# A change to a kernel

A Trainium2 kernel in raw Bass. Each change is traced through the code before it is run; then its result is given, and at the end why.

## The inputs

From the reference program:

~~~python
kernel_name = 'mk_adaln_d2_jaxref_r8_111f4b'
~~~

The reference program's inputs, by name, type and shape:

~~~text
L0_attn_x: float32 [8, 512, 128]
L0_attn_w_qkv: float32 [128, 384]
L0_attn_b_qkv: float32 [384]
L0_attn_w_proj: float32 [128, 128]
L0_attn_b_proj: float32 [128]
L0_ffn_W1: float32 [8, 256, 128]
L0_ffn_b1: float32 [8, 256]
L0_ffn_W2: float32 [8, 128, 256]
L0_ffn_b2: float32 [8, 128]
L0_ffn_Wg: float32 [8, 128]
L0_ffn_bg: float32 [8]
L0_c: float32 [8, 128]
L0_wmod: float32 [128, 768]
L1_attn_Wq: float32 [128, 768]
L1_attn_Wk: float32 [128, 768]
L1_attn_Wv: float32 [128, 1536]
L1_attn_Wg: float32 [128, 1536]
L1_attn_Wo: float32 [1536, 128]
L1_attn_conv_q: float32 [768, 4]
L1_attn_conv_k: float32 [768, 4]
L1_attn_conv_v: float32 [1536, 4]
L1_attn_Wgk: float32 [128, 12]
L1_attn_Wb: float32 [128, 12]
L1_attn_b_b: float32 [12]
L1_attn_A_log: float32 [12]
L1_attn_dt_bias: float32 [12]
L1_attn_g_norm_weight: float32 [128]
L1_ffn_router_w: float32 [128, 8]
L1_ffn_w1: float32 [128, 512]
L1_ffn_b1: float32 [512]
L1_ffn_w2: float32 [512, 128]
L1_ffn_b2: float32 [128]
L1_c: float32 [8, 128]
L1_wmod: float32 [128, 768]
~~~

## The kernel

This version passes the check below. Parts that the changes do not touch are left out, as marked.

~~~python
from contextlib import ExitStack
import concourse.bass as bass
from concourse import mybir
F32 = mybir.dt.float32
BF16 = mybir.dt.bfloat16
U32 = mybir.dt.uint32
ALU = mybir.AluOpType
ACT = mybir.ActivationFunctionType
AX = mybir.AxisListType
P = 128
MASKED = -1.0e30
ENTER, LEAVE = (0, 3), 4
# ... lines 13 to 19 stand in the diff
    "top_d": 1, "top_e": 1, "comb_ready": 1, "ct_ps": 1, "ct_sb": 1, "b2_ps": 1, "hid_ps": 16, "hid_sb": 16,
    "moe_ps": 8, "moe_acc": 8, "gb_ps": 1, "gb_z": 1, "gb_e": 1, "gk_ready": 1, "z_ps": 20, "tap0": 20, "taps": 20, "taps_added": 20,
    "qkv_t": 20, "vt_ps": 8, "v_tok": 8, "vd_ps": 4, "vd_ready": 4, "gm_ready": 4, "small_ps": 1, "kt_ps": 8, "qt_ps": 8, "dec_ready": 1,
    "k_sq": 8, "q_sq": 8, "k_ss": 4, "q_ss": 4, "k_norm": 4, "q_norm": 4, "beta_ready": 4, "v_scaled": 4, "kd_ready": 4, "lower_ps": 16, "l_ps": 12,
    "dt_ready": 12, "g_ps": 12, "gd_ready": 12, "qk2_ps": 12, "pt_ready": 12,
    "bm_ready": 6, "dt_scaled": 6, "pt_scaled": 12, "b_out": 512, "b_in": 64, "t_ready": 4, "t_out": 64, "t_in": 512, "x_zero": 1, "lv_ps": 64, "lv_16": 24,
    "lv_sb": 40, "ks_ps": 12, "r_ready": 12, "qs_ps": 12, "qse_ready": 12, "yd_ps": 12, "dl_ready": 12, "pd_ps": 12,
    "o_ready": 12, "su_ps": 6, "sd_ready": 3, "s_ready": 7, "gt_ps": 12, "gate_ready": 12, "osq_ready": 6,
    "ot_ready": 4, "of_ready": 4, "on_ready": 3, "og_ready": 3, "og_ps": 12, "ogt_ready": 12, "wo_ps": 4,
    "wo_done": 4, "rt_ps": 1, "rt_d": 1, "rt_e": 1, "rt_ready": 1, "f_ps": 4, "f_sb": 4, "f2_ps": 1,
}
def at(b, signal, k, ahead=0):
    return b * IN_ROW[signal.name] + ahead * IN_ROW[signal.name] + k
def wide(ap, shape):
    return ap.unsqueeze(len(ap.shape)).to_broadcast(shape)
def adaln_two_layers(nc, L0_attn_x, L0_attn_w_qkv, L0_attn_b_qkv, L0_attn_w_proj, L0_attn_b_proj, L0_ffn_W1, L0_ffn_b1,
                     L0_ffn_W2, L0_ffn_b2, L0_ffn_Wg, L0_ffn_bg, L0_c, L0_wmod, L1_attn_Wq, L1_attn_Wk, L1_attn_Wv,
                     L1_attn_Wg, L1_attn_Wo, L1_attn_conv_q, L1_attn_conv_k, L1_attn_conv_v, L1_attn_Wgk, L1_attn_Wb,
                     L1_attn_b_b, L1_attn_A_log, L1_attn_dt_bias, L1_attn_g_norm_weight, L1_ffn_router_w, L1_ffn_w1,
                     L1_ffn_b1, L1_ffn_w2, L1_ffn_b2, L1_c, L1_wmod, out):
    NB, T, D = L0_attn_x.shape
    NT = T // P
    HA, DA = 16, 8
    SA = DA ** -0.5
    PARTS = 3
    KS = PARTS * PARTS * DA
    NE, HID = L0_ffn_W1.shape[:2]
# ... lines 47 to 52 left out
    HS = [slice(0, 8, 2), slice(1, 8, 2), slice(8, 12)]
# ... lines 54 to 57 left out
    NQK, NCV = 2 * NP, 2 * NP + HD
# ... lines 59 to 63 left out
    with ExitStack() as ctx:
# ... lines 65 to 68 left out
        banks = ctx.enter_context(nc.psum_tensor("bank", [P, 8 * 512], F32))
        PS = [banks[:, 512 * i:512 * (i + 1)] for i in range(8)]
        def sig(name):
            return ctx.enter_context(nc.semaphore(name))
        ident = sb("ident", [P, P])
# ... lines 74 to 114 left out
        xn = sb("xn", [P, NT, D])
        h_pad = sb("h_pad", [P, 8 + T])
        h_t = h_pad[:, 8:8 + T]
# ... lines 118 to 122 left out
        vq = sb("vq", [P, NQK * T + NT * HD * DV])
        qk_t = vq[:, 0:NQK * T].rearrange("p (n t) -> p n t", t=T)
        v_all = vq[:, NQK * T:].rearrange("p (c h v) -> p c h v", c=NT, h=HD)
        half = HA * T // 2
        q_stack = vq[:, 0:half].bitcast(BF16).rearrange("p (h t) -> p h t", h=HA)
        k_stack = vq[:, half:2 * half].bitcast(BF16).rearrange("p (h t) -> p h t", h=HA)
        v32 = vq[:, 2 * half:2 * half + NT * HA * 32].rearrange("p (c h d) -> p c h d", c=NT, h=HA)
        o = 2 * half + NT * HA * 32
        y32 = vq[:, o:o + 4 * T].rearrange("p (g t) -> p g t", g=4)
# ... lines 132 to 146 left out
        h_0 = bm_a[:, 0:T]
# ... lines 148 to 176 left out
        acc = arena[:, 8 * HW:8 * HW + 4 * T].rearrange("p (i t) -> p i t", i=4)
        acc2 = ob_a.rearrange("p (i t) -> p i t", i=3)
        def second(n):
            return sd_a[:, 0:T] if n == NCT - 1 else acc2[:, n % 3, :]
        v_t = arena[:, 8 * HW + 4 * T:8 * HW + 8 * T].rearrange("p (i t) -> p i t", i=4)
# ... lines 182 to 186 left out
        hid = arena[:, o:o + 2 * HT * T].rearrange("p (i j t) -> p i j t", i=2, j=HT)
        o += 2 * HT * T
        moe = arena[:, o:o + T].rearrange("p (c d) -> p c d", c=NT)
        o += T
        p_t = [arena[:, a:a + 4 * 10 * P].rearrange("p (i w) -> p i w", i=4) for a in (0, 14 * HW - 4 * 10 * P)]
        qkf = sb("qkf", [P, 2, T])
        rest = sb("rest", [P, T])
        qkp = sb("qkp", [P, 2, PARTS, T], BF16)
        y_tok = arena[:, 5632:5632 + T].rearrange("p (c d) -> p c d", c=NT)
        y_t = arena[:, 6144:6144 + T]
        wide_t = arena[:, 6656:6656 + T].rearrange("p (c d) -> p c d", c=NT)
        hid1 = arena[:, 0:FT * T].rearrange("p (j t) -> p j t", j=FT)
# ... lines 199 to 207 left out
        comb_t = arena[0:NE, o:o + T]
        idx = sb("idx", [P, NT, 8], U32)
        stack_rows = [dram(n, [P, HA, T], BF16) for n in ("q_rows", "k_rows")]
        m_bounce = dram("m_bounce", [2, PARTS, HG * T], BF16)
# ... lines 212 to 227 left out
        ln_var, ln_rstd, ln_xn, ln_ps, h_ready = [sig(n) for n in ("ln_var", "ln_rstd", "ln_xn", "ln_ps", "h_ready")]
        dve_step, act_step = sig("dve_step"), sig("act_step")
        qk_ps, qk_f, qk_parts, rest_made, v_ps, v_ready = [sig(n) for n in (
            "qk_ps", "qk_f", "qk_parts", "rest_made", "v_ps", "v_ready")]
        stacks_in = [sig("stacks_in_low"), sig("stacks_in_high")]
        parts_out = [sig("parts_out_q"), sig("parts_out_k")]
        s_ps, s_max, m_parts, m_ps, m_sb, m_out = [sig(n) for n in (
            "s_ps", "s_max", "m_parts", "m_ps", "m_sb", "m_out")]
        m_in = [sig("m_in_0"), sig("m_in_1")]
        st_ps, p_ready, pv_ps, y_sb, yt_ps, y_norm, y2_ps, y2_sb, proj_ps = [sig(n) for n in (
            "st_ps", "p_ready", "pv_ps", "y_sb", "yt_ps", "y_norm", "y2_ps", "y2_sb", "proj_ps")]
        lg_ps, top_d, top_e, comb_ready, ct_ps, ct_sb, b2_ps, hid_ps, hid_sb, moe_ps, moe_acc = [sig(n) for n in (
            "lg_ps", "top_d", "top_e", "comb_ready", "ct_ps", "ct_sb", "b2_ps", "hid_ps", "hid_sb", "moe_ps", "moe_acc")]
        gb_ps, gb_z, gb_e, gk_ready = [sig(n) for n in ("gb_ps", "gb_z", "gb_e", "gk_ready")]
        z_ps, tap0, taps, taps_added, qkv_t, vt_ps, v_tok, vd_ps, vd_ready = [sig(n) for n in (
            "z_ps", "tap0", "taps", "taps_added", "qkv_t", "vt_ps", "v_tok", "vd_ps", "vd_ready")]
        gm_ready, small_ps, kt_ps, qt_ps, dec_ready, k_sq, q_sq = [sig(n) for n in (
            "gm_ready", "small_ps", "kt_ps", "qt_ps", "dec_ready", "k_sq", "q_sq")]
        k_ss, q_ss, k_norm, q_norm, beta_ready, v_scaled, kd_ready = [sig(n) for n in (
            "k_ss", "q_ss", "k_norm", "q_norm", "beta_ready", "v_scaled", "kd_ready")]
        lower_ps = sig("lower_ps")
        l_ps, dt_ready, g_ps, gd_ready, qk2_ps, pt_ready, bm_ready = [sig(n) for n in (
            "l_ps", "dt_ready", "g_ps", "gd_ready", "qk2_ps", "pt_ready", "bm_ready")]
        dt_scaled, pt_scaled = sig("dt_scaled"), sig("pt_scaled")
        b_out, b_in, t_ready, t_out, t_in = [sig(n) for n in ("b_out", "b_in", "t_ready", "t_out", "t_in")]
        x_zero, lv_ps, lv_16, lv_sb, lv_go = [sig(n) for n in ("x_zero", "lv_ps", "lv_16", "lv_sb", "lv_go")]
        ks_ps, r_ready, qs_ps, qse_ready, yd_ps, dl_ready, pd_ps, o_ready, su_ps, sd_ready, s_ready = [sig(n) for n in (
            "ks_ps", "r_ready", "qs_ps", "qse_ready", "yd_ps", "dl_ready", "pd_ps", "o_ready", "su_ps", "sd_ready", "s_ready")]
        gt_ps, gate_ready, osq_ready, ot_ready, of_ready, on_ready, og_ready, og_ps, ogt_ready, wo_ps, wo_done = [
            sig(n) for n in ("gt_ps", "gate_ready", "osq_ready", "ot_ready", "of_ready", "on_ready", "og_ready", "og_ps",
                             "ogt_ready", "wo_ps", "wo_done")]
        rt_ps, rt_d, rt_e, rt_ready, f_ps, f_sb, f2_ps = [sig(n) for n in (
            "rt_ps", "rt_d", "rt_e", "rt_ready", "f_ps", "f_sb", "f2_ps")]
        ln_bank = PS[0]
        qk_banks, v_bank = PS[0:2], PS[2]
        y2_bank, proj_bank = PS[4], PS[5]
        max_banks, y_bank, yt_bank = [PS[0], PS[7]], PS[5], PS[7]
        HALF = [(t, range(h, h + n)) for t, n in enumerate((8, 4, 2, 2)) for h in range(0, HG, n)]
        NU = len(HALF)
        UNITS = [(t, range(hs.start + HG * i, hs.stop + HG * i)) for i in range(2) for t, hs in HALF]
        def unit_banks(u):
            return [(1, 3), (3, 5)][u % 2] if u < NU else [(3, 5), (6, 8)][(u - NU) % 2]
        def unit_scores(u):
            t, hs = UNITS[u]
            a, z = unit_banks(u)
            per_bank = len(hs) // 2
            pair = banks[:, 512 * a:512 * z].rearrange("p (i w) -> p i w", i=2)
            return pair[:, :, 0:per_bank * (t + 1) * P].rearrange("p i (h w) -> p i h w", h=per_bank)
        def score_t_bank(h, i):
            return PS[(3, 4, 6)[i] if h >= HG and h % 2 == 0 else i]
        logit_bank, comb_bank, b2_bank = PS[1], PS[0], PS[1]
        rt_bank = PS[0]
        def hid_bank(n):
            return PS[2 + n % 4]
        def moe_bank(e):
            return PS[6 + e % 2]
        gb_bank = PS[1]
        LEAD_TILES = NQK + 3
        def z_slot(n):
            return n if n < LEAD_TILES else n + 1
        def z_bank(n):
            return PS[2 + z_slot(n) % 3]
        def vd_slot(c):
            return [None, LEAD_TILES, NCT + 1, NCT + 2][c]
        def vd_bank(c):
            return PS[2 + vd_slot(c) % 3] if c else PS[6]
        def vt_bank(i):
            return PS[6 + i % 2]
        dec_bank, few_banks = PS[5], [PS[0], PS[1], PS[5]]
        def k_banks(c):
            return [PS[6:8], few_banks, PS[2:4], PS[2:4]][c]
        def q_banks(c):
            return PS[0:2] if c else PS[6:8]
        def l_banks(c):
            return few_banks if c < 2 else PS[2:5]
        def g_banks(c):
            return few_banks if c < 2 else PS[0:3]
        def qk2_banks(c):
            return few_banks if c < 2 else PS[3:6]
        low_banks, high_banks, ks_banks, su_banks = PS[0:3], PS[3:6], PS[5:8], PS[6:8]
        og_banks = PS[5:8]
        def wo_bank(c):
            return [PS[6], PS[6], PS[1], PS[0]][c]
        def gate_banks(c):
            return [[PS[7], PS[6], PS[2]], [PS[7], PS[2], PS[6]], [PS[2], PS[7], PS[6]], [PS[3], PS[6], PS[7]]][c]
        def level_bank(s, g):
            return PS[s % 2 * 4 + g]
        def f_bank(j):
            return PS[6 + j % 2]
        f2_bank = PS[5]
# ... lines 318 to 391 left out
            (wv_raw[:, 0, :], L1_attn_Wv),
            (w1raw.rearrange("p (e j) d -> p e j d", j=HT), L0_ffn_W1.rearrange("e (j p) d -> p e j d", p=P)),
            (w2raw.rearrange("p (e j) m -> p e j m", j=HT), L0_ffn_W2.rearrange("e o (j m) -> o e j m", m=P)),
        ]
        first_loads = [
            (c_t[:, 0, :], L0_c.rearrange("b d -> d b")), (c_t[:, 1, :], L1_c.rearrange("b d -> d b")),
            (wmod[:, 0], L0_wmod.rearrange("p (j d) -> p j d", j=6)), (wmod[:, 1], L1_wmod.rearrange("p (j d) -> p j d", j=6)),
            (wqkv[:, :], L0_attn_w_qkv), (bqk[:, :], L0_attn_b_qkv[0:2 * D].rearrange("(s m) -> m s", s=2)),
            (bv[:, :], L0_attn_b_qkv[2 * D:3 * D].partition_broadcast(P)),
        ]
        FIRST_LOADS, CONSTS = 16 * len(first_loads), 16 * len(const_loads)
        NW = NE * HT
        ctx.enter_context(nc.allow_non_contiguous_dma("small constants, and blocks that change partitions"))
        block = ctx.enter_context(nc.Block())
        @block.tensor
        def _(pe):
            mm, tr = nc.tensor.matmul, nc.tensor.transpose
            pe.wait_ge(first_in, FIRST_LOADS)
            pe.wait_ge(silu_c, 1)
            pe.wait_ge(masks_made, 1)
            for i, (l, j) in enumerate([(l, j) for l in range(2) for j in (0, 1, 3, 4)]):
                mm(PS[0][:, i * NB:(i + 1) * NB], wmod[:, l, j, :], c_t[:, l, :], start=True, stop=True)
            for l in range(2):
                last = mm(PS[1][0:NB, l * 2 * D:(l + 1) * 2 * D].rearrange("b (j d) -> b j d", j=2), c_t[:, l, :],
                          wmod[:, l, 2::3, :], start=True, stop=True)
            last.then_inc(prologue_ps, 1)
            def keep_warm(bank, n):
# ... lines 419 to 432 stand in the diff
                    mm(qk_banks[i][:, :], wqkv[:, i * D:(i + 1) * D], h_0, start=True, stop=True).then_inc(qk_ps, 1)
                for t in range(NT):
                    last = mm(v_bank[:, t * D:(t + 1) * D], h_0[:, t * P:(t + 1) * P], wqkv[:, 2 * D:3 * D], start=True, stop=True)
                last.then_inc(v_ps, 1)
            def scores(b, ahead, u):
                t, hs = UNITS[u]
                if u == 0:
                    pe.wait_ge(stacks_in[0], at(b, stacks_in[0], 32, ahead))
                    pe.wait_ge(v_ready, at(b, v_ready, 1, ahead))
                elif u == NU:
                    pe.wait_ge(stacks_in[1], at(b, stacks_in[1], 32, ahead))
                    pe.wait_ge(s_max, at(b, s_max, NU - 1, ahead))
                elif u != 1 and u != NU + 1:
                    pe.wait_ge(s_max, at(b, s_max, u - 1, ahead))
                e = (t + 1) * P
                per_bank = len(hs) // 2
                for i in range(2):
                    ps = PS[unit_banks(u)[0] + i][:, 0:per_bank * e].rearrange("p (h w) -> p h w", h=per_bank)
                    for j in range(per_bank):
                        h = hs[per_bank * i + j]
                        mm(ps[:, j, :], q_stack[:, h, t * P:e], k_stack[:, h, 0:e], start=(j == 0), stop=False)
                    last = mm(ps[:, :, t * P:e], ident_bf[:, :], mask_q[:, 0:per_bank, :], start=False, stop=True)
                last.then_inc(s_ps, 1)
            def move_maxima(b, ahead, i):
                pe.wait_ge(m_parts, at(b, m_parts, i + 1, ahead))
                tr(max_banks[i][0:MR, 0:P // 2].bitcast(BF16), mparts[:, i, :, :].rearrange("p n m -> p (n m)"), ident_bf[:, :]).then_inc(m_ps, 1)
            enter_norm(0, 0)
            enter_qkv(0, 0)
            pe.wait_ge(consts_in, CONSTS)
            pe.wait_ge(v_ready, 1)
            for i in range(2 * NW):
                n = i // 4
                if i % 4 == 0 and n >= 6:
                    pe.wait_ge(weights_turned, n - 6 + 1)
                raw = w1raw if i < NW else w2raw
                last = tr(PS[2 + n % 6][:, i % 4 * P:(i % 4 + 1) * P], raw[:, i % NW, :], ident[:, :])
                if i % 4 == 3:
                    last.then_inc(prologue_ps, 1)
            pe.wait_ge(weights_turned, 2 * NW // 4)
            for u in range(NU):
                scores(0, 0, u)
            move_maxima(0, 0, 0)
            with pe.Fori(0, NB) as b:
                lowers = [0]
                def layer_norm(k):
                    bank, n = {1: (7, 22), 2: (5, 24), LEAVE: (7, 2)}[k]
# ... lines 479 to 485 stand in the diff
                def scores_t(h):
                    if h % HG == 0:
                        pe.wait_ge(m_in[h // HG], at(b, m_in[h // HG], 16))
                    for i, lot in enumerate(([0], [1], [2, 3])):
                        ps, c0 = score_t_bank(h, i), 0
                        if h > HG:
                            pe.wait_ge(p_ready, at(b, p_ready, 3 * (h - 2) + i + 1))
                        elif h == HG:
                            pe.wait_ge(s_max, at(b, s_max, 2 * NU))
                        elif h:
                            pe.wait_ge(p_ready, at(b, p_ready, 3 * (h - 1) + i + 1))
                        for j in lot:
                            n = T - j * P
                            mm(ps[:, c0:c0 + n], k_stack[:, h, j * P:(j + 1) * P], q_stack[:, h, j * P:T],
                               start=(c0 == 0), stop=False)
                            c0 += n
                        diagonal = ps[:, 0:P] if len(lot) == 1 else ps[:, :].rearrange("p (j w) -> p j w", j=2)[:, :, 0:P]
                        fill = mask_k[:, 0, :] if len(lot) == 1 else mask_k[:, 0:2, :]
                        mm(diagonal, ident_bf[:, :], fill, start=False, stop=True).then_inc(st_ps, 1)
                def weigh(g):
                    if g:
                        pe.wait_ge(y_sb, at(b, y_sb, g))
                    else:
                        pe.wait_ge(v_pads, at(b, v_pads, 1))
                        pe.wait_ge(x_done, at(b, x_done, 1))
                    c0 = 0
                    for j in range(NT):
                        if j < 3:
                            pe.wait_ge(p_ready, at(b, p_ready, 12 * g + 10 + j))
                        n = T - j * P
                        for i in range(4):
                            last = mm(y_bank[32 * i:32 * i + 32, j * P:T], v32[:, j, 4 * g + i, :], p_t[g % 2][:, i, c0:c0 + n],
# ... lines 518 to 520 left out
                def turn(g):
# ... lines 522 to 526 left out
                    for t in range(NT):
                        last = tr(yt_bank[:, t * P:(t + 1) * P], y32[:, g, t * P:(t + 1) * P], ident[:, :])
# ... lines 529 to 557 left out
                for t in range(NT):
                    last = tr(ps[:, t * P:(t + 1) * P], y_tok[:, t, :], ident[:, :])
# ... lines 560 to 592 left out
                for t in range(NT):
                    last = tr(ps[0:NE, t * P:(t + 1) * P], comb[:, t, :], ident[:, :])
# ... lines 595 to 610 left out
                def to_tokens(n):
# ... lines 612 to 618 left out
                    for t in range(NT):
                        last = tr(ps[:, t * P:(t + 1) * P], v_t[:, n % 4, t * P:(t + 1) * P], ident[:, :])
# ... lines 621 to 657 left out
                def to_rows(c, first, done, banks):
                    for i, lot in enumerate((range(0, 4), range(4, NP))):
                        if first == 0 and c < 2:
                            pe.wait_ge(k_sq, at(b, k_sq, 2 * c + i + 1))
                        for j in lot:
                            last = tr(banks[i][:, j % 4 * P:(j % 4 + 1) * P], qk_t[:, first + j, c * P:(c + 1) * P], ident[:, :])
# ... lines 664 to 690 left out
                def key_row(g, j):
                    h = range(HD)[HS[g]][j]
                    return h, slice(DK * (h % 2), DK * (h % 2) + DK)
                def key_products(c, banks, with_first, done, ready):
                    sl = slice(c * P, (c + 1) * P)
# ... lines 696 to 718 left out
                def levels(c):
# ... lines 720 to 731 left out
                    for s in range(8):
                        keep_warm(3, {3: 4, 4: 2, 6: 2}.get(s, 0))
                        for g in range(NL):
# ... lines 735 to 747 left out
                            for j in range(LH):
# ... lines 749 to 756 left out
                                for q in (0, DK) if s != 4 else (0,):
                                    r = slice(q, q + DK)
                                    up, low = slice(q, q + 32), slice(q + 32, q + DK)
# ... lines 760 to 782 left out
                    if c == 0:
                        gate_group(c, 1)
                        pe.wait_ge(gd_ready, at(b, gd_ready, NG * (c + 3)))
                        gate_group(c, 2)
                    elif c + 1 < NT:
                        if c == 1:
                            pe.wait_ge(gd_ready, at(b, gd_ready, NG * (c + 3)))
                        gate_group(c, 1)
                        pe.wait_ge(wo_done, at(b, wo_done, c))
                        gate_group(c, 2)
                    else:
                        pe.wait_ge(gate_ready, at(b, gate_ready, NG * c))
                        gate_group(c, 1)
                        gate_group(c, 2)
                def gate_group(c, g):
                    mm(gate_banks(c)[g][:, :], h_t[:, c * P:(c + 1) * P], wgate[:, g * 512:(g + 1) * 512], start=True, stop=True).then_inc(gt_ps, 1)
                def state_products(c, first, done, banks):
                    sl = slice(c * P, (c + 1) * P)
                    for n, (g, j) in enumerate(BY_ROWS):
                        if n == LOWER_FROM:
                            pe.wait_ge(lower_ps, lower())
                        h, rows = key_row(g, j)
                        last = mm(banks[g][:, j * P:(j + 1) * P], qk_t[rows, first + h // 2, sl], state[rows, h // 2, :], start=True, stop=True)
                        if n == UPPER_DONE:
                            last.then_inc(lower_ps, 1)
                        if n == LAST[g]:
                            last.then_inc(done, 1)
# ... lines 810 to 816 stand in the diff
                    else:
                        pe.wait_ge(gate_ready, at(b, gate_ready, NG * (c if c + 1 < NT else NT)))
                    state_products(c, NP, ks_ps, ks_banks)
                def query_part(c):
                    if c + 2 < NT:
                        pe.wait_ge(q_sq, at(b, q_sq, 2 * (c + 3)))
                        pe.wait_ge(dt_ready, at(b, dt_ready, NG * (c + 3)))
                    elif c + 1 == NT:
                        pe.wait_ge(qk_f, at(b, qk_f, 2, 1))
                        pe.wait_ge(v_ready, at(b, v_ready, 1, 1))
                    state_products(c, 0, qs_ps, low_banks)
                def unknowns(c):
                    for g in range(NG):
                        if g == 0 and c == 0:
                            pe.wait_ge(x_zero, at(b, x_zero, 1))
                        if g < 2 and c + 2 < NT:
                            pe.wait_ge(dt_ready, at(b, dt_ready, NG * (c + 2) + g + 2))
                        pe.wait_ge(r_ready, at(b, r_ready, NG * c + g + 1))
                        ps = high_banks[g]
                        for j, h in enumerate(range(HD)[HS[g]]):
                            last = mm(ps[:, j * P:(j + 1) * P], xw[:, h, :], rb[:, h, :], start=True, stop=True)
                        last.then_inc(yd_ps, 1)
                def outputs(c):
                    if c + 1 < NT:
                        pe.wait_ge(kd_ready, at(b, kd_ready, c + 1))
                        for i, lot in enumerate((range(0, 4), range(4, NP))):
                            pe.wait_ge(dl_ready, at(b, dl_ready, NG * c + (2 if i == 0 else 3)))
# ... lines 844 to 859 left out
                def turn_out(c):
                    if c + 1 < NT:
                        pe.wait_ge(og_ready, at(b, og_ready, c + 1))
                    for g in range(NG):
# ... lines 864 to 868 left out
                        for j in range(GH):
                            last = tr(ps[:, j * P:(j + 1) * P], og[:, GH * g + j, :], ident[:, :])
# ... lines 871 to 912 left out
        def _(dve):
# ... lines 914 to 928 left out
            ps4 = PS[0][:, 0:8 * NB].rearrange("p (n k b) -> p n k b", k=2, b=NB)
            V.tensor_copy(mod4[:, :, 0, 0:NB], ps4[:, :, 0, :])
            then(V.tensor_scalar(mod4[:, :, 1, 0:NB], ps4[:, :, 1, :], 1.0, None, ALU.add))
            V.tensor_copy(mod_t[:, :, NB:NB + 1], mod_t[:, :, 0:1])
            then(V.tensor_copy(g_tmp, PS[1][0:NB, :]))
            def make_gates():
# ... lines 935 to 937 left out
                V.scalar_tensor_tensor(g_rows, g_tmp, -1.0, g_rows, ALU.add, ALU.mult).then_inc(gates_made, 1)
            def turn_weights():
                for n in range(2 * NW // 4):
                    dve.wait_ge(prologue_ps, n + 2)
                    dst = w1t if n < NW // 4 else w2t
                    V.tensor_copy(dst[:, n % (NW // 4) * 4:n % (NW // 4) * 4 + 4, :],
                                  PS[2 + n % 6][:, :].rearrange("p (n m) -> p n m", m=P)).then_inc(weights_turned, 1)
                dve.wait_ge(consts_in, CONSTS)
                dve.wait_ge(act_pro, 1)
                V.tensor_scalar(neg_a[:, :], neg_a[:, :], -1.0, None, ALU.mult)
                then(V.tensor_scalar(wo[:, :, :], wo[:, :, :], gnorm[:, 0:1], None, ALU.mult))
            row, steps = [0], [0]
            def step():
                steps[0] += 1
                return at(row[0], dve_step, steps[0])
            def statistics(b, k, src):
                for t in range(NT):
                    last = V.bn_stats(st[:, t, :], src[:, t, :])
                last.then_inc(dve_step, 1)
                dve.wait_ge(dve_step, step())
                V.tensor_tensor(mv[:, 0, :], st[:, :, 1], st[:, :, 4], ALU.add)
                V.tensor_tensor(mv[:, 2, :], st[:, :, 2], st[:, :, 5], ALU.add)
                V.tensor_tensor(mv[:, 1, :], st[:, :, 1], st[:, :, 4], ALU.subtract).then_inc(dve_step, 1)
                dve.wait_ge(dve_step, step())
                V.tensor_scalar(mv[:, 0, :], mv[:, 0, :], 0.5, None, ALU.mult)
                V.scalar_tensor_tensor(mv[:, 1, :], mv[:, 1, :], D / 4.0, mv[:, 1, :], ALU.mult, ALU.mult).then_inc(dve_step, 1)
                dve.wait_ge(dve_step, step())
                V.tensor_tensor(mv[:, 1, :], mv[:, 1, :], mv[:, 2, :], ALU.add).then_inc(ln_var, 1)
            def normalise(b, k, src):
# ... lines 967 to 976 stand in the diff
                dve.wait_ge(dve_step, step())
                statistics(b, ENTER[ahead], xin)
            def enter_norm(b, ahead):
                normalise(b, ENTER[ahead], xin)
            def enter_h(b, ahead):
                modulate(b, ENTER[ahead], h_0, mod_0[:, :])
            def enter_qkv(b, ahead):
                dve.wait_ge(v_ps, at(b, v_ps, 1, ahead))
                V.tensor_tensor(v32[:, :, :, 0:DA], v_bank[:, :].rearrange("p (c h d) -> p c h d", c=NT, h=HA),
                                bv[:, :].rearrange("p (h d) -> p h d", h=HA).unsqueeze(1).to_broadcast([P, NT, HA, DA]), ALU.add).then_inc(v_ready, 1)
            def row_max(b, ahead, u):
                t, hs = UNITS[u]
                dve.wait_ge(s_ps, at(b, s_ps, u + 1, ahead))
                dst = mx[:, hs.start:hs.stop, t].rearrange("p (i h) -> p i h", i=2)
                V.reduce_max(dst, unit_scores(u), AX.X).then_inc(s_max, 1)
            def split_maxima(b, ahead, i):
                m = mx[:, HG * i:HG * (i + 1), :].rearrange("p h c -> p (h c)")
                dve.wait_ge(s_max, at(b, s_max, NU * (i + 1), ahead))
                V.tensor_scalar(mparts[:, i, 0, :], m, -1.0, None, ALU.mult).then_inc(dve_step, 1)
                dve.wait_ge(dve_step, step())
                V.scalar_tensor_tensor(mrest[:, :], m, -1.0, mparts[:, i, 0, :], ALU.mult, ALU.subtract).then_inc(dve_step, 1)
                dve.wait_ge(dve_step, step())
                V.tensor_copy(mparts[:, i, 1, :], mrest[:, :]).then_inc(dve_step, 1)
                dve.wait_ge(dve_step, step())
                V.tensor_tensor(mparts[:, i, 2, :], mrest[:, :], mparts[:, i, 1, :], ALU.subtract).then_inc(m_parts, 1)
            enter_stats(0, 0)
            enter_norm(0, 0)
# ... lines 1004 to 1011 left out
            with dve.Fori(0, NB) as b:
# ... lines 1013 to 1039 left out
                V.tensor_tensor(xs[:, :, :], xin[:, :, :], wide_t, ALU.add).then_inc(xin_free, 1)
# ... lines 1041 to 1048 left out
                V.tensor_tensor(logits, raw, bgate[:, :].unsqueeze(1).to_broadcast([P, NT, NE]), ALU.add).then_inc(dve_step, 1)
# ... lines 1050 to 1063 left out
                V.tensor_scalar(diff, ex, 1.0, None, ALU.add).then_inc(dve_step, 1)
# ... lines 1065 to 1074 left out
                V.tensor_tensor(comb[:, :, :], comb[:, :, :], com2, ALU.add).then_inc(comb_ready, 1)
# ... lines 1076 to 1079 left out
                for e in range(NE):
# ... lines 1081 to 1083 left out
                    for t in range(NT):
                        last = V.scalar_tensor_tensor(moe[:, t, :], moe_bank(e)[:, t * D:(t + 1) * D], comb[:, t, e:e + 1],
                                                      moe[:, t, :], ALU.mult, ALU.add)
# ... lines 1087 to 1090 left out
                V.tensor_tensor(xs[:, :, :], xs[:, :, :], moe, ALU.add).then_inc(dve_step, 1)
# ... lines 1092 to 1101 left out
                V.tensor_tensor(zb, ps[:, :, 1, :], over_tiles(beta_bias), ALU.add)
                V.tensor_tensor(z, ps[:, :, 0, :], over_tiles(dt_bias), ALU.add).then_inc(dve_step, 1)
# ... lines 1104 to 1106 left out
                V.scalar_tensor_tensor(z, z, 0.0, ln1, ALU.max, ALU.add).then_inc(dve_step, 1)
                dve.wait_ge(dve_step, step())
                V.tensor_tensor(gk[:, :, :], z, over_tiles(neg_a), ALU.mult)
                V.tensor_scalar(zb, zb, 1.0, None, ALU.add).then_inc(dve_step, 1)
                dve.wait_ge(dve_step, step())
                V.reciprocal(beta[:, :, :], zb).then_inc(gk_ready, 1)
                def convolve(i):
                    for n in lots(tap_stops)[i]:
                        dve.wait_ge(tap0, at(b, tap0, n + 1))
                        ps, a = z_bank(n), acc[:, n % 4, :]
                        for k in (2, 3):
                            ins = V.scalar_tensor_tensor(a[:, k:T], ps[:, 0:T - k], conv[:, n, 3 - k:4 - k], a[:, k:T], ALU.mult, ALU.add)
# ... lines 1119 to 1151 left out
                def subst(c):
# ... lines 1153 to 1159 left out
                    for i in range(1, BS):
# ... lines 1161 to 1163 left out
                        V.tensor_reduce(blk_t[:, i * BS:i * BS + i], tmp, AX.X, ALU.add, negate=True).then_inc(dve_step, 1)
                        dve.wait_ge(dve_step, step())
                    V.tensor_copy(blk_x[:, :].rearrange("p (c k) -> p c k", k=BS), cols).then_inc(t_ready, 1)
                def levels(c):
                    dve.wait_ge(t_in, at(b, t_in, 16 * NBK * (c + 1)))
                    for s in range(3):
                        for g in range(NL):
                            hs = slice(LH * g, LH * (g + 1))
# ... lines 1172 to 1187 left out
                def differences(c):
                    dve.wait_ge(v_scaled, at(b, v_scaled, c + 1))
                    for g in range(NG):
                        dve.wait_ge(ks_ps, at(b, ks_ps, NG * c + g + 1))
                        ps = ks_banks[g]
                        for j, h in enumerate(range(HD)[HS[g]]):
                            ins = V.scalar_tensor_tensor(rb[:, h, :], ps[:, j * P:(j + 1) * P], neg_dec[:, c, h:h + 1], v_all[:, c, h, :], ALU.mult, ALU.add)
                        ins.then_inc(r_ready, 1)
                def outputs(c):
                    if c + 1 < NT:
                        dve.wait_ge(sd_ready, at(b, sd_ready, c + 1))
                        for i in range(2):
# ... lines 1200 to 1202 left out
                            ns = slice(4 * i, min(4 * i + 4, NP))
                            n = ns.stop - ns.start
                            V.tensor_tensor(state[:, ns, :], su_banks[i][:, 0:n * DV].rearrange("p (n v) -> p n v", n=n), sdec[:, ns, :], ALU.add).then_inc(s_ready, 1)
                    for g, hs in enumerate(HS):
# ... lines 1207 to 1210 left out
                        V.tensor_tensor(ob[:, hs, :], low_banks[g][:, :].rearrange("p (h t) -> p h t", h=GH), qse[:, hs, :], ALU.add).then_inc(o_ready, 1)
# ... lines 1212 to 1244 left out
                def project(c):
# ... lines 1246 to 1248 left out
                    V.tensor_tensor(xs[:, c, :], xs[:, c, :], wide_x(c), ALU.add).then_inc(wo_done, 1)
                def wide_x(c):
                    return xn[:, c, :]
# ... lines 1252 to 1282 left out
                V.tensor_tensor(tot, p2[:, :, 0], p2[:, :, 1], ALU.add).then_inc(dve_step, 1)
# ... lines 1284 to 1288 left out
                V.tensor_tensor(tot, p2[:, :, 0], p2[:, :, 1], ALU.add).then_inc(rt_ready, 1)
                dve.wait_ge(rt_ready, at(b, rt_ready, 1))
                dve.wait_ge(b2_gated, at(b, b2_gated, 1))
                for t in range(NT):
                    last = V.scalar_tensor_tensor(xs[:, t, :], gated[:, 1, :], tot[:, t:t + 1], xs[:, t, :], ALU.mult, ALU.add)
# ... lines 1294 to 1299 left out
                for t in range(NT):
                    last = V.scalar_tensor_tensor(xn[:, t, :], f2_bank[:, t * D:(t + 1) * D], tot[:, t:t + 1], gates[:, 3, :], ALU.mult, ALU.mult)
                last.then_inc(dve_step, 1)
                dve.wait_ge(dve_step, step())
                V.tensor_tensor(xs[:, :, :], xs[:, :, :], xn[:, :, :], ALU.add).then_inc(x_done, 1)
        @block.scalar
        def _(act):
# ... lines 1307 to 1310 left out
            n = (P - KS) * HA * T // P
            act.dma_start(flat(stack_rows[0][KS:P]).rearrange("(p w) -> p w", p=P), zero_src[:, 0:n]).then_inc(spare_rows, 16)
            n = (P - KS - PARTS) * HA * T // P
# ... lines 1314 to 1319 left out
            def step():
                steps[0] += 1
                return at(row[0], act_step, steps[0])
            def deviation(b, k):
                act.wait_ge(ln_var, at(b, ln_var, k + 1))
                A.activation(lnv[:, :], mv[:, 1, :], ACT.Ln, scale=1.0 / D, bias=eps5[:, 0:1]).then_inc(act_step, 1)
                act.wait_ge(act_step, step())
                A.activation(rstd[:, :], lnv[:, :], ACT.Exp, scale=-0.5).then_inc(ln_rstd, 1)
            def enter_stats(b, ahead):
                deviation(b, ENTER[ahead])
# ... lines 1330 to 1348 left out
            with act.Fori(0, NB) as b:
# ... lines 1350 to 1356 left out
                for h in range(HA):
# ... lines 1358 to 1360 left out
                    for i, n in enumerate((T, T - P, T - 2 * P + P)):
# ... lines 1362 to 1386 left out
                A.activation(az, az, ACT.Exp).then_inc(act_step, 1)
                act.wait_ge(act_step, step())
                A.activation(ln1, az, ACT.Ln, bias=ones[:, 0:1]).then_inc(gb_e, 1)
                def first_tap(n):
# ... lines 1391 to 1394 left out
                    A.activation(second(n)[:, 0:T - 1], z_bank(n)[:, 0:T - 1], ACT.Identity, scale=conv[:, n, 2:3]).then_inc(tap0, 1)
                def silu(n):
# ... lines 1397 to 1399 left out
                    dst = qk_t[:, n, :] if n < NQK else v_t[:, n % 4, :]
                    A.activation(dst, acc[:, n % 4, :], ACT.Silu).then_inc(qkv_t, 1)
# ... lines 1402 to 1452 left out
                def key_scale(c):
                    act.wait_ge(k_ss, at(b, k_ss, c + 1))
                    A.activation(ssq[:, c, HD:2 * HD], ssq[:, c, HD:2 * HD], ACT.Ln, bias=eps6[:, 0:1]).then_inc(act_step, 1)
                    act.wait_ge(act_step, step())
                    A.activation(rn[:, c, HD:2 * HD], ssq[:, c, HD:2 * HD], ACT.Exp, scale=0.5).then_inc(act_step, 1)
                    act.wait_ge(act_step, step())
                    A.activation(ssq[:, c, HD:2 * HD], ssq[:, c, HD:2 * HD], ACT.Exp, scale=-1.0).then_inc(k_norm, 1)
                def query_scale(c):
                    act.wait_ge(q_ss, at(b, q_ss, c + 1))
                    A.activation(ssq[:, c, 0:HD], ssq[:, c, 0:HD], ACT.Ln, bias=eps6[:, 0:1]).then_inc(act_step, 1)
                    act.wait_ge(act_step, step())
# ... lines 1464 to 1470 left out
                def levels(c):
                    lower = [(slice(32, 64), slice(0, 32)), (slice(96, P), slice(64, 96))]
                    for s in range(3, 8):
                        for g in range(NL):
                            hs = slice(LH * g, LH * (g + 1))
# ... lines 1476 to 1514 left out
                def rms(c):
                    act.wait_ge(ot_ready, at(b, ot_ready, c + 1))
                    A.activation(fac[:, 0, :], fac[:, 0, :], ACT.Ln, scale=1.0 / DV, bias=eps5[:, 0:1]).then_inc(act_step, 1)
                    act.wait_ge(act_step, step())
# ... lines 1519 to 1541 left out
        def _(pool):
# ... lines 1543 to 1551 left out
            G.memset(ident[:, :], 0.0)
# ... lines 1553 to 1566 left out
            keep(ident[:, :], [[-1, P]], 0, 1, 1.0, ALU.not_equal)
# ... lines 1568 to 1577 left out
            def parts(b, ahead, i):
# ... lines 1579 to 1581 left out
                f, one = qkf[:, i, :], ones[:, 0:1].to_broadcast([P, T])
# ... lines 1583 to 1587 left out
                pool.wait_ge(qk_parts, at(b, qk_parts, PARTS * i + 2, ahead))
                G.tensor_tensor(rest[:, :], rest[:, :], qkp[:, i, 1, :], ALU.subtract).then_inc(rest_made, 1)
                pool.wait_ge(rest_made, at(b, rest_made, 2 * i + 2, ahead))
                G.tensor_tensor(qkp[:, i, 2, :], rest[:, :], one, ALU.mult).then_inc(qk_parts, 1)
                pool.wait_ge(qk_parts, at(b, qk_parts, PARTS * i + 3, ahead))
            def enter_q(b, ahead):
                parts(b, ahead, 0)
            def enter_k(b, ahead):
                parts(b, ahead, 1)
            def enter_qkv(b, ahead):
                if ahead:
                    pool.wait_ge(r_ready, at(b, r_ready, NG * (NT - 1)))
                else:
                    pool.wait_ge(x_done, at(b, x_done, 1))
                pad = v_pad[:, :].unsqueeze(1).unsqueeze(1).to_broadcast([P, NT, HA, 32 - DA])
                G.tensor_tensor(v32[:, :, :, DA:32], pad, pad, ALU.mult).then_inc(v_pads, 1)
            enter_q(0, 0)
            enter_k(0, 0)
            enter_qkv(0, 0)
            pool.wait_ge(consts_in, CONSTS)
            per_tap = tap_rows.rearrange("p (n k) -> p k n", k=4)
            values = wv_raw[:, 0, (HD - VD) * DV:HD * DV]
            for k in range(1, 4):
                G.tensor_tensor(wv_raw[:, 1, (k - 1) * VD * DV:k * VD * DV], values, per_tap[:, 3 - k, :], ALU.mult)
            G.tensor_tensor(values, values, per_tap[:, 3, :], ALU.mult).then_inc(wv_made, 1)
            with pool.Fori(0, NB) as b:
                pool.wait_ge(gates_in, at(b, gates_in, 16))
# ... lines 1615 to 1621 stand in the diff
                        pool.wait_ge(taps, at(b, taps, n + 1))
                        G.tensor_tensor(acc[:, n % 4, 1:T], acc[:, n % 4, 1:T], second(n)[:, 0:T - 1], ALU.add).then_inc(taps_added, 1)
                def mask(c):
                    if c == 0:
                        pool.wait_ge(gk_ready, at(b, gk_ready, 1))
                    else:
                        pool.wait_ge(l_ps, at(b, l_ps, NG * c))
                    G.tensor_tensor(gm[:, :, :], upto[:, :].unsqueeze(1).to_broadcast([P, HD, P]), wide(gk[:, c, :], [P, HD, P]), ALU.mult).then_inc(gm_ready, 1)
                def scale_decays(c):
                    pool.wait_ge(beta_ready, at(b, beta_ready, c + 1))
                    for g in range(NG):
                        hs = slice(GH * g, GH * (g + 1))
                        pool.wait_ge(dt_ready, at(b, dt_ready, NG * c + g + 1))
                        G.tensor_tensor(dt[:, hs, :], dt[:, hs, :], wide(beta[:, c, hs], [P, GH, P]), ALU.mult).then_inc(dt_scaled, 1)
                def gram(c):
                    for g, hs in enumerate(HS):
                        pool.wait_ge(gd_ready, at(b, gd_ready, NG * c + g + 1))
                        if g == 0:
                            pool.wait_ge(beta_ready, at(b, beta_ready, c + 1))
                        G.tensor_tensor(bms[c % 2][:, hs, :], bms[c % 2][:, hs, :], wide(beta[:, c, hs], [P, GH, P]), ALU.mult).then_inc(bm_ready, 1)
                def gate_keys(c):
                    pool.wait_ge(beta_ready, at(b, beta_ready, c + 1))
                    pool.wait_ge(dec_ready, at(b, dec_ready, 1))
                    pool.wait_ge(k_sq, at(b, k_sq, 2 * (c + 1)))
                    if c >= 2:
                        pool.wait_ge(su_ps, at(b, su_ps, 2 * (c - 1)))
# ... lines 1648 to 1680 left out
        def _(sp):
# ... lines 1682 to 1684 left out
            def enter_parts(b, ahead):
# ... lines 1686 to 1695 left out
                for i in range(2):
                    for stack, source, out in zip((q_stack, k_stack), stack_rows, parts_out):
                        if i == 0:
                            sp.wait_ge(out, at(b, out, IN_ROW[out.name], ahead))
                        hs = slice(8 * i, 8 * i + 8)
                        sp.dma_start(stack[:, hs, :], source[:, hs, :]).then_inc(stacks_in[i], 16)
            def maxima(b, ahead, i):
# ... lines 1703 to 1705 left out
                sp.dma_start(q_stack[KS:KS + PARTS, HG * i:HG * (i + 1), :], m_bounce[i].rearrange("p (h t) -> p h t", t=T)).then_inc(m_in[i], 16)
            for dst, src in first_loads[0:4]:
                sp.dma_start(dst, src).then_inc(first_in, 16)
            tokens(0, 0)
            for dst, src in first_loads[4:]:
                sp.dma_start(dst, src).then_inc(first_in, 16)
            for dst, src in const_loads:
                sp.dma_start(dst, src).then_inc(consts_in, 16)
# ... lines 1714 to 1720 left out
            with sp.Fori(0, NB) as b:
# ... lines 1722 to 1734 left out
                for c in range(NT):
# ... lines 1736 to 1739 left out
                    for q in range(NBK):
                        r = slice(BS * q, BS * (q + 1))
# ... lines 1742 to 1747 left out
                    for q in range(NBK):
                        r, d = slice(BS * q, BS * (q + 1)), slice(BS * q % DK, BS * q % DK + BS)
# ... lines 1750 to 1778 left out
~~~

## The check

Each version is built for the chip and then run in the instruction-level simulator with its race detector on. The run must end, and the outputs must be finite and agree with the reference within bounds. A version can fail by a data race, a semaphore race, a deadlock, NaN or inf, wrong values, a read of memory that it has not written, or a refusal by the build. The simulator fills memory that was never written with NaN and refuses most reads of bytes that still belong to an earlier tile. The race detector takes semaphore waits and drains, with what follows from them, as order. Queue order serves between TensorE's matmuls and transposes, except in the row-tile case below; on another engine it does not order a compute instruction's write after an earlier compute instruction's read, whatever the distance. It also counts as data races, when nothing orders them, two engines on one PSUM bank and 32-partition quadrant, reads included; two matmuls from different row tiles of one tiling mode into one bank and quadrant; and two Pool instructions in which different Q7 cores both read or both write the same 16 partitions, the cores being counted from each operand's start partition. A wait on an engine's compute instruction covers its earlier compute instructions. Most reads of SBUF or PSUM bytes last written under another tensor's name are refused, padding included.

## Change 1, to the kernel above

~~~diff
--- before.py
+++ after.py
@@ -13,7 +13,7 @@
 EXP_LN = "natural_log_exp_and_others"
 IN_ROW = {
     "x_in": 16, "b2_gated": 1, "bp_gated": 1, "x_biased": 1, "w_in": 32, "wc_in": 64, "gates_in": 16, "v_pads": 1, "xin_free": 1, "x_done": 1, "out_sent": 16,
-    "ln_var": 4, "ln_rstd": 4, "ln_xn": 4, "ln_ps": 4, "h_ready": 4, "dve_step": 215, "act_step": 21, "pool_step": 0,
+    "ln_var": 4, "ln_rstd": 4, "ln_xn": 8, "ln_ps": 8, "h_ready": 8, "dve_step": 215, "act_step": 21, "pool_step": 0,
     "qk_ps": 2, "qk_f": 2, "qk_parts": 6, "rest_made": 4, "v_ps": 1, "v_ready": 1, "parts_out_q": 144, "parts_out_k": 144, "stacks_in_low": 32, "stacks_in_high": 32, "s_ps": 22,
     "s_max": 22, "m_parts": 2, "m_ps": 2, "m_sb": 2, "m_out": 32, "m_in_0": 16, "m_in_1": 16, "st_ps": 48,
     "p_ready": 48, "pv_ps": 4, "y_sb": 4, "yt_ps": 4, "y_norm": 4, "y2_ps": 1, "y2_sb": 1, "proj_ps": 1, "lg_ps": 1,
@@ -419,14 +419,16 @@
                 for _ in range(n):
                     mm(PS[bank][:, :], ident_bf[:, :], mask_k[:, :, :].rearrange("p h w -> p (h w)"), start=True, stop=True)
             def transpose_norm(b, k):
-                pe.wait_ge(ln_xn, at(b, ln_xn, k + 1))
                 for t in range(NT):
+                    if t % 2 == 0:
+                        pe.wait_ge(ln_xn, at(b, ln_xn, 2 * k + t // 2 + 1))
                     last = tr(ln_bank[:, t * P:(t + 1) * P], xn[:, t, :], ident[:, :])
-                last.then_inc(ln_ps, 1)
+                    if t % 2:
+                        last.then_inc(ln_ps, 1)
             def enter_norm(b, ahead):
                 transpose_norm(b, ENTER[ahead])
             def enter_qkv(b, ahead):
-                pe.wait_ge(h_ready, at(b, h_ready, ENTER[ahead] + 1))
+                pe.wait_ge(h_ready, at(b, h_ready, 2 * ENTER[ahead] + 2))
                 if ahead:
                     pe.wait_ge(gate_ready, at(b, gate_ready, NG * (NT - 1)))
                 for i in range(2):
@@ -479,7 +481,7 @@
                     keep_warm(bank, n)
                     transpose_norm(b, k)
                     keep_warm(bank, 4)
-                    pe.wait_ge(h_ready, at(b, h_ready, k + 1))
+                    pe.wait_ge(h_ready, at(b, h_ready, 2 * k + 2))
                 def lower():
                     lowers[0] += 1
                     return at(b, lower_ps, lowers[0])
@@ -810,7 +812,7 @@
                 def key_part(c):
                     pe.wait_ge(s_ready, at(b, s_ready, 2 * c + 1))
                     if c + 1 == NT:
-                        pe.wait_ge(h_ready, at(b, h_ready, ENTER[1] + 1))
+                        pe.wait_ge(h_ready, at(b, h_ready, 2 * ENTER[1] + 2))
                     pe.wait_ge(lv_sb, at(b, lv_sb, L_SB * (c + 1)))
                     if c == 0:
                         pe.wait_ge(v_tok, at(b, v_tok, NTOK))
@@ -967,10 +969,13 @@
                 dve.wait_ge(ln_rstd, at(b, ln_rstd, k + 1))
                 for t in range(NT):
                     last = V.tensor_scalar(xn[:, t, :], src[:, t, :], mv[:, 0, t:t + 1], rstd[:, t:t + 1], ALU.subtract, ALU.mult)
-                last.then_inc(ln_xn, 1)
+                    if t % 2:
+                        last.then_inc(ln_xn, 1)
             def modulate(b, k, dst, mod):
-                dve.wait_ge(ln_ps, at(b, ln_ps, k + 1))
-                V.tensor_scalar(dst, ln_bank[:, :], mod[:, 1:2], mod[:, 0:1], ALU.mult, ALU.add).then_inc(h_ready, 1)
+                for i in range(2):
+                    half = slice(T // 2 * i, T // 2 * (i + 1))
+                    dve.wait_ge(ln_ps, at(b, ln_ps, 2 * k + i + 1))
+                    V.tensor_scalar(dst[:, half], ln_bank[:, half], mod[:, 1:2], mod[:, 0:1], ALU.mult, ALU.add).then_inc(h_ready, 1)
             def enter_stats(b, ahead):
                 dve.wait_ge(x_in, at(b, x_in, 16, ahead))
                 V.tensor_copy(mod_0[:, :], mod_t[:, 0:2, bass.ds(b + ahead, 1)].rearrange("p n a -> p (n a)")).then_inc(dve_step, 1)
@@ -1615,7 +1620,7 @@
                 G.tensor_tensor(gated[:, 1, :], b2f[:, :], gates[:, 3, :], ALU.mult).then_inc(b2_gated, 1)
                 G.tensor_tensor(gated[:, 0, :], bproj[:, :], gates[:, 0, :], ALU.mult).then_inc(bp_gated, 1)
                 pool.wait_ge(bp_gated, at(b, bp_gated, 1))
-                pool.wait_ge(ln_xn, at(b, ln_xn, 1))
+                pool.wait_ge(ln_xn, at(b, ln_xn, 2))
                 G.tensor_tensor(xin[:, :, :], xin[:, :, :], gated[:, 0, :].unsqueeze(1).to_broadcast([P, NT, D]), ALU.add).then_inc(x_biased, 1)
                 def convolve(i):
                     for n in lots(add_stops)[i]:
~~~

### Trace

1. The hunks in order.
 - `IN_ROW`: `ln_xn`, `ln_ps`, `h_ready` go from 4 to 8 per row.
 - PE `transpose_norm`: the wait on `ln_xn` moves inside the loop, at t = 0 and t = 2, and `ln_ps` is incremented at t = 1 and t = 3. It writes `ln_bank` (PS[0]) and reads `xn`.
 - PE `enter_qkv`, `layer_norm`, `key_part`: the `h_ready` targets become 2k+2.
 - DVE `normalise`: `ln_xn` is incremented at t = 1 and t = 3.
 - DVE `modulate`: one `tensor_scalar` over 512 columns becomes two over 256, each with its own `ln_ps` wait and `h_ready` increment.
 - Pool: `ln_xn` target 1 becomes 2.

2. Counts. `normalise` makes two increments of `ln_xn` per call, `transpose_norm` two of `ln_ps`, and `modulate` two of `h_ready`. NT is 4, because `ln_bank` holds NT*P columns and is read whole against T columns of one 512-column bank. The calls are k = 0 before the loop, then k = 1, 2, `ENTER[1]` = 3 and `LEAVE` = 4 in each row. Row 0 ends at 2*(1+4) = 10. Row 1 with k = 1 has base 8, so its targets are 8 + 2*1 + 1 = 11 and 12, which are the next two increments. A row adds 8, equal to the new constants. The counts close.

3. Can a wait be too early or unreachable? `enter_qkv` with ahead = 0 waits for `h_ready` 2, after both halves of k = 0. With ahead = 1 it waits for 2*3+2 = 8, and k = 3 supplies the seventh and eighth. `key_part` uses the same 8. `layer_norm(1)` waits for 4, both halves of k = 1. Pool in row 0 waits for `ln_xn` 2, which is the end of the k = 0 normalise, so its in-place add to `xin` follows all four reads of `src`. In row 1 it waits for 10, the end of k = 4 in row 0, which is later than the entering norm. These close.

4. Is there a cycle? For k = 0, DVE increments `ln_xn` to 1 and then 2 without waiting on PE in between. PE passes its t = 0 wait at 1, transposes tiles 0 and 1, sets `ln_ps` to 1, passes its t = 2 wait at 2, transposes tiles 2 and 3, and sets `ln_ps` to 2. DVE passes 1 and then 2 and raises `h_ready` to 2, and PE leaves `enter_qkv`'s wait. No step waits on a later one, so no deadlock appears.

5. The `xn` buffer. PE reads `xn[:, 0:2, :]` while DVE may still write `xn[:, 2:4, :]`. These are different bytes in SBUF, which has no bank rule of PSUM's kind. The wait at t = 0 covers the DVE writes of t = 0 and t = 1, since the increment sits on t = 1 and a wait on an engine's compute instruction covers its earlier compute instructions. The wait at t = 2 covers the rest. Closed.

6. The `ln_bank` accesses within one norm. `ln_bank = PS[0]` is `banks[:, 0:512]` in F32, 2048 bytes per partition, exactly one bank. Tiles 0 and 1 take columns 0 to 255, and tiles 2 and 3 take columns 256 to 511. Every transpose and every `modulate` half spans the 128 partitions, so all four quadrants.
 The question: what orders DVE's read of columns 0 to 255 against PE's write of columns 256 to 511?
 - PE: after tile 1, `last.then_inc(ln_ps, 1)`; then `pe.wait_ge(ln_xn, at(b, ln_xn, 2 * k + t // 2 + 1))`, which for k = 0 is 2; then the transposes of tiles 2 and 3.
 - DVE: `dve.wait_ge(ln_ps, at(b, ln_ps, 2 * k + i + 1))`, which for i = 0 is 1; then the read of `ln_bank[:, half]`.
 The read waits only for tiles 0 and 1. The writes of tiles 2 and 3 wait only for `ln_xn` 2, which DVE raised in `normalise`, before the read. Neither has an edge to the other.

7. Do disjoint columns save it? The Trainium skill's PSUM page says that a TensorE write and a VectorE read in the same bank and quadrant at once are a collision, even at disjoint columns, and that guarding goes by bank and quadrant rather than by address. The stated check counts two engines on one bank and quadrant as a data race. Disjoint columns do not save it.

8. Could a left-out wait order the pair? Lines 1004 to 1011, between DVE's `enter_norm(0, 0)` and the loop, are not printed. On PE, `enter_norm(0, 0)` is followed by `enter_qkv(0, 0)`, whose first line waits for `h_ready` 2. Both `h_ready` increments come from `modulate`, so until the first read and the second one are done PE signals nothing after tile 3 other than `ln_ps` 2 itself. `prologue_ps` increments after its first come later than that wait. So to place the first read after tiles 2 and 3, some wait would have to take `ln_ps` 2 ahead of the first half, and the printed `modulate` waits for 1. The opposite order, tiles 2 and 3 after the read, would need PE to wait for `h_ready` 1, and its printed wait inside the loop is on `ln_xn` only.

9. The same pair in the loop. For k = 1, `layer_norm` runs `transpose_norm`, then `keep_warm(bank, 4)` with no increment, then the wait for `h_ready` 4. The DVE half 0 needs `ln_ps` 3, and tiles 2 and 3 follow `ln_xn` 4. Again there is no edge. k = 2 has the same shape. For k = 3 other PE work runs between, so left-out waits could cover that call; it is not needed for the finding.
 Before the change, `modulate` waited for the single `ln_ps` increment on tile 3, so the whole bank was written before any read.

10. The second half. The read of columns 256 to 511 waits for `ln_ps` 2k+2, after tile 3, so no later PE write of the same norm remains. `mm(qk_banks[0])` also writes PS[0], but after `h_ready` 2k+2, hence after both reads. The next norm's transposes wait for a later `ln_xn`, raised by DVE after the earlier `modulate`. These close.

11. Operands. `dst[:, half]` slices `h_0` (a view of T columns) or another [P, T] destination; `tensor_scalar` with one PSUM input, an SBUF output and [P, 1] scalars keeps its form. The local name `half` hides the outer one only inside `modulate`, and the outer `half` is used in the slices that build `q_stack` and `k_stack`. Nothing here is refused.

12. Weighing. Counts, buffers and shapes close, and no wait is unreachable. One fault remains: from k = 0 on, DVE reads PS[0] columns 0 to 255 after `ln_ps` 1 while PE's transposes of tiles 2 and 3 into the same bank and quadrants are unordered with it. It is met in the prologue, before any output exists, and an order-based detector sees it whatever the timing. The forecast is a data race on the PSUM bank.

Verdict before the run: it fails with a data race (chance of passing: 3 in 100).

### Result

The version failed with a data race.

~~~text
PsumBankConflict: PSUM bank conflict (core 0): DVE READ(bank) and the earlier PE WRITE(bank) both use PSUM bank 0, partitions 0-31, and nothing orders them: the earlier instruction is PE instruction #14 and engine DVE is only synchronized with PE instructions through #12.
Prior Instruction I-70 :  PE Matmult out=[dt.float32@bank_set+384:[[4096, 128], [1, 128]]] in=[dt.float32@ident_set:[[128, 128], [1, 128]], dt.float32@xn_set+384:[[512, 128], [1, 128]]] start_tensor_calc=True stop_tensor_calc=True is_transpose=True tile_size=(128, 128) tile_position=(0, 0)  update:S[ln_ps]++1
Current Instruction I-2819 : DVE TensorScalarPtr wait:S[ln_ps]>=1 out=[dt.float32@arena_set+7680:[[21504, 128], [1, 256]]] in=[dt.float32@bank_set:[[4096, 128], [1, 256]], dt.float32@mod_0_set+1:[[2, 128], [1, 1]], dt.float32@mod_0_set:[[2, 128], [1, 1]]] op0=AluOpType.mult reverse0=False op1=AluOpType.add reverse1=False apply_transpose=False is_tensor_scalar_addr=False is_scalar_tensor_tensor=False is_tensor_tensor_scan=False negate_second_output=False  update:S[h_ready]++1
~~~

## Trying a fix

Step 6 found it: the message's DVE read, waiting for `ln_ps` 1, is `modulate`'s half 0; PE #14, at bank offset 384, is tile 3, beyond the synchronized #12. Both halves must wait for `2 * k + 2`; a second bank would depend on left-out lines.

~~~diff
--- before.py
+++ after.py
@@ -973,7 +973,7 @@
                         last.then_inc(ln_xn, 1)
             def modulate(b, k, dst, mod):
+                dve.wait_ge(ln_ps, at(b, ln_ps, 2 * k + 2))
                 for i in range(2):
                     half = slice(T // 2 * i, T // 2 * (i + 1))
-                    dve.wait_ge(ln_ps, at(b, ln_ps, 2 * k + i + 1))
                     V.tensor_scalar(dst[:, half], ln_bank[:, half], mod[:, 1:2], mod[:, 0:1], ALU.mult, ALU.add).then_inc(h_ready, 1)
             def enter_stats(b, ahead):
~~~

`ln_ps` 2k+2 comes from tile 3, so all four transposes precede either read of PS[0], for every k. PE needs only `ln_xn` to get there, and DVE has raised both counts in `normalise`, so no cycle arises. Transposes of tiles 0 and 1 may still run beside the later normalising. All increment counts stay. The remaining risk is a left-out wait on `ln_xn`, `ln_ps` or `h_ready` with an old target, which seems unlikely. Chance of passing: 91 in 100.

The patched version passed the check.

The run confirms that `ln_ps` 2k+2 orders every transpose before both reads; the patched version was not run on a chip. It cures the fault. Given up: half 0's read beside tiles 2 and 3; no printed wait now uses the first `ln_ps` count alone. "Both halves must wait" is too strong: half 1 already did. Half 0 could instead use its own bank, or PE could wait for `h_ready` 2k+1 before tiles 2 and 3. "PE needs only `ln_xn`" holds inside `transpose_norm`; earlier PE also waits for `masks_made`.

## Why change 1 failed

The rule is the check's, and the Trainium skill's PSUM page states it too: guard by bank and quadrant, not by address.

The kernel before the change had one `ln_ps` increment per norm, on tile 3, so its read followed all four writes.

A chip can be harmed: by that page overlapping accesses raise `PSUM_COLLISION` and reads return wrong data. Whether these overlap in time was not run.

The trace in hindsight. Steps 6 and 7 decided it, and both hold.

Recounted, `ln_xn` reaches 2 + 8 = 10 by the end of row 0, and row 1's first targets are 11 and 12, as step 2 has it. The patched version keeps these counts and passes.

Step 8 faced left-out lines 1004 to 1011 and argued from printed ones; the failing run settles that nothing there orders the pair. Step 9 left k = 3 open, and no run settles it for the failing version. The trace named no second fault, and the patched version showed none.

To carry over. When the handoff of a PSUM bank between two engines is split into parts with their own semaphore counts, check whether the producer may still write the bank and quadrant of a part that the consumer is reading; parts that share a bank and quadrant need a wait that orders the two accesses, one way or the other.
